# Final normalisation pass: output stores moved from the scalar engine's queue to the sync engine's, and pair indices loaded for two groups at a time

A Trainium2 kernel in raw Bass, reviewed for correctness before it was run.

## The reference

~~~python
import numpy as np
import jax
import jax.numpy as jnp
def _softmax(x, axis=-1):
    return jax.nn.softmax(x, axis=axis)
def _gelu(x):
    return jax.nn.gelu(x, approximate=True)
def _silu(x):
    return jax.nn.silu(x)
def _sigmoid(x):
    return jax.nn.sigmoid(x)
def _layernorm(x, axis=-1, eps=1e-05):
    m = jnp.mean(x, axis=axis, keepdims=True)
    v = jnp.var(x, axis=axis, keepdims=True)
    return (x - m) / jnp.sqrt(v + eps)
def _scatter_add(tgt, idx, src, axis=0):
    return tgt.at[idx].add(src)
def _segment_sum(src, seg, n):
    return jax.ops.segment_sum(src, seg, n)
kernel_name = 'mk_gnn_resnorm_d1_gnn_r32_f652a3'
def setup_inputs(seed: int=0):
    np.random.seed(seed)
    _w = jnp.asarray
    def _rec_inputs():
        import jax
        import jax.numpy as jnp
        _gk = jax.random.key(seed)
        x = -0.0005121 + 1.001 * jax.random.normal(jax.random.fold_in(_gk, 1), (50000, 64), jnp.float32)
        src = jax.random.randint(jax.random.fold_in(_gk, 2), (50000,), 0, 50000, jnp.int32)
        dst = jnp.minimum((50000 * jax.random.uniform(jax.random.fold_in(_gk, 3), (50000,)) ** 2.0).astype(jnp.int32), 49999)
        _o = jnp.argsort(dst, stable=True)
        src = src[_o]
        dst = dst[_o]
        return (x, src, dst)
    x, src, dst = _rec_inputs()
    def _L0_gnn_setup():
        import jax, jax.numpy as jnp
        import numpy as np
        N = 50000
        E = 25000
        D = 64
        L = 3
        def _edge_conv(x, src, dst, w1, bb1, w2, bb2):
            xi = x[dst]
            xj = x[src]
            m = jnp.concatenate([xi, xj - xi], axis=-1)
            h = jax.nn.relu(m @ w1 + bb1) @ w2 + bb2
            agg = jax.ops.segment_sum(h, dst, num_segments=N)
            cnt = jax.ops.segment_sum(jnp.ones((dst.shape[0],), h.dtype), dst, num_segments=N)
            return agg / jnp.maximum(cnt, 1.0)[:, None]
        key = jax.random.key(seed)
        k_x, k_e, k_w1, k_w2 = jax.random.split(key, 4)
        s = 0.05
        x = jax.random.normal(k_x, (N, D), jnp.float32)
        edge_index = jax.random.randint(k_e, (2, E), 0, N)
        W1 = jax.random.normal(k_w1, (L, 2 * D, 4 * D), jnp.float32) * s
        b1 = jnp.zeros((L, 4 * D), jnp.float32)
        W2 = jax.random.normal(k_w2, (L, 4 * D, D), jnp.float32) * s
        b2 = jnp.zeros((L, D), jnp.float32)
        return {'x': x, 'edge_index': edge_index, 'W1': W1, 'b1': b1, 'W2': W2, 'b2': b2}
    _L0_gnn_all = _L0_gnn_setup()
    _L0_gnn_in = {k: v for k, v in _L0_gnn_all.items() if k in ('W1', 'b1', 'W2', 'b2')}
    del _L0_gnn_all
    return {'x': x, 'src': src, 'dst': dst, 'L0_gnn_W1': _L0_gnn_in['W1'], 'L0_gnn_b1': _L0_gnn_in['b1'], 'L0_gnn_W2': _L0_gnn_in['W2'], 'L0_gnn_b2': _L0_gnn_in['b2']}
def reference(x, src, dst, L0_gnn_W1, L0_gnn_b1, L0_gnn_W2, L0_gnn_b2):
    import jax
    import jax.numpy as jnp
    def _L0_gnn_ref(x, edge_index, W1, b1, W2, b2):
        import jax, jax.numpy as jnp
        import numpy as np
        N = 50000
        E = 25000
        D = 64
        L = 3
        def _edge_conv(x, src, dst, w1, bb1, w2, bb2):
            xi = x[dst]
            xj = x[src]
            m = jnp.concatenate([xi, xj - xi], axis=-1)
            h = jax.nn.relu(m @ w1 + bb1) @ w2 + bb2
            agg = jax.ops.segment_sum(h, dst, num_segments=N)
            cnt = jax.ops.segment_sum(jnp.ones((dst.shape[0],), h.dtype), dst, num_segments=N)
            return agg / jnp.maximum(cnt, 1.0)[:, None]
        src = edge_index[0]
        dst = edge_index[1]
        for l in range(L):
            x = _edge_conv(x, src, dst, W1[l], b1[l], W2[l], b2[l])
            if l < L - 1:
                x = jax.nn.relu(x)
        return x
    edge_index = jnp.stack([src, dst])
    x = _layernorm(x + _L0_gnn_ref(x, edge_index, L0_gnn_W1, L0_gnn_b1, L0_gnn_W2, L0_gnn_b2), axis=-1)
    return x
_drawn_inputs = setup_inputs
def setup_inputs(seed=0):
    import zlib
    import numpy as np
    out = dict(_drawn_inputs(seed))
    spreads = {'L0_gnn_b1': (0.0, 0.1), 'L0_gnn_b2': (0.0, 0.1)}
    factors = {'L0_gnn_W1': 2.722}
    for name, (base, spread) in spreads.items():
        noise = np.random.default_rng([zlib.crc32(name.encode()), seed]).standard_normal(out[name].shape)
        drawn = base * np.exp(spread * noise) if base else spread * noise
        out[name] = jnp.asarray(drawn.astype(out[name].dtype))
    for name, factor in factors.items():
        out[name] = (out[name] * factor).astype(out[name].dtype)
    return out
~~~

## The kernel before

This version passed the check below.

Parts that the change does not touch are left out, as marked.

~~~python
from contextlib import ExitStack
import concourse.bass as bass
from concourse import mybir
F32 = mybir.dt.float32
BF16 = mybir.dt.bfloat16
I32 = mybir.dt.int32
I16 = mybir.dt.int16
U8 = mybir.dt.uint8
ALU = mybir.AluOpType
ACT = mybir.ActivationFunctionType
AX = mybir.AxisListType
P = 128
N = 50000
E = 50000
D = 64
HID = 256
HH = HID // P
L = 3
T = 4
G = T * P
NG = -(-max(N, E) // G)
R = NG * G
ZERO_ROW = R
W = D + 2
PITCH = 2 * D + 2
COUNT = D
SLOTS = 4
EPS = 1e-5
XT_SLOTS = 7
XT_ROUNDS = NG // XT_SLOTS
CHUNK = R // XT_ROUNDS
OH = 8
OH_ROUNDS = NG * T // OH
def uses(k):
    return -(-(NG - k) // SLOTS)
def program(nc, x, src, dst, dst_next, dst_prev, dst_line, dst_line_back, w1, b1, w2, b2, out):
    ctx = ExitStack()
    with ctx:
        def sb(name, shape, dt=F32):
            return ctx.enter_context(nc.sbuf_tensor(name, shape, dt))
        def ps(name, shape):
            return ctx.enter_context(nc.psum_tensor(name, shape, F32))
        def sem(name):
            return ctx.enter_context(nc.semaphore(name))
        def sems(name, n):
            return [sem(f"{name}{k}") for k in range(n)]
        node_table = nc.dram_tensor("node_table", [R, W], F32).ap()
        xi_rows = nc.dram_tensor("xi_rows", [R, D], F32).ap()
        edge_rows = [nc.dram_tensor(f"edge_rows{l}", [R + 1, D if l < L - 1 else 2 * D], F32).ap() for l in range(L)]
        goes_on = nc.dram_tensor("goes_on", [2, R], U8).ap()
        def by_group(table):
            return table[0:R, :].rearrange("(g p t) d -> g p (t d)", p=P, t=T)
        ident = sb("ident", [P, P])
        before = sb("before", [P, NG])
        iota_lo = sb("iota_lo", [P, G], I16)
        iota_hi = sb("iota_hi", [P, NG])
        w1_sb = sb("w1_sb", [P, L, HID])
        w1b_low = sb("w1b_low", [D, L, HID])
        w2_sb = sb("w2_sb", [P, L, HH, D + 1])
        b1_sb = sb("b1_sb", [P, L * HH])
        b2_sb = sb("b2_sb", [D + 1, L])
        eps = sb("eps", [P, 1])
        src_i = sb("src_i", [P, NG * T], I32)
        dst_i = sb("dst_i", [P, NG * T], I32)
        dst_row = sb("dst_row", [P, NG * T], I32)
# ... lines 66 to 78 left out
        made_all = sb("made_all", [P, SLOTS * T * 2 * D])
        made = [made_all[:, k * T * 2 * D:(k + 1) * T * 2 * D] for k in range(SLOTS)]
        oh_lo = made_all[:, :].bitcast(BF16).rearrange("p (a t g) -> p a t g", a=2, t=OH // 2)
        zeros16 = sb("zeros16", [P, G], BF16)
# ... lines 83 to 90 left out
        before_scale = sb("before_scale", [P, NG * 2])
        pair_row = sb("pair_row", [P, NG * 2], I32)
        xt = [sb(f"xt{k}", [P, T, W]) for k in range(XT_SLOTS)]
        idx = [sb(f"idx{k}", [P, T], I32) for k in range(SLOTS)]
        rows = [sb(f"rows{k}", [P, T, PITCH]) for k in range(SLOTS)]
        flat = [r[:, :, :].rearrange("p t w -> p (t w)") for r in rows]
# ... lines 97 to 110 left out
        back_ps = ps("back_ps", [P, T, P])
        count_ps = hidden_ps[0][0:NG, 0, :]
        prefix_ps = hidden_ps[0][0:NG, 1, 0:1]
        facts_ps = [bank.rearrange("p (t h) -> p t h", t=T)[:, :, 0:NG] for bank in
                    (hidden_ps[1][:, 0, :], hidden_ps[1][:, 1, :], feat_ps[0][:, :], feat_ps[1][:, :])]
        dst_in = sem("dst_in")
        edges_in = sem("edges_in")
        weights_in = sem("weights_in")
        zero_row_in = sem("zero_row_in")
        constants = sem("constants")
        index_made = sem("index_made")
        parts_cut = sem("parts_cut")
        parts_made = sem("parts_made")
        weights_made = sem("weights_made")
        zeros_made = sem("zeros_made")
        onehot_made = sem("onehot_made")
        onehot_used = sem("onehot_used")
        counted = sem("counted")
        totals_made = sem("totals_made")
        prefixed = sem("prefixed")
        upto_step = sem("upto_step")
        facts_turned = sem("facts_turned")
        place_made = sem("place_made")
        facts_made = sem("facts_made")
        xt_loaded = sems("xt_loaded", XT_SLOTS)
        xt_filled = sem("xt_filled")
        xt_stored = sems("xt_stored", XT_SLOTS)
        line_in = sem("line_in")
        line_compared = sem("line_compared")
        line_stored = sem("line_stored")
        runs_in = sem("runs_in")
        run_end_made = sem("run_end_made")
        idx_loaded = sems("idx_loaded", SLOTS)
        pairs_loaded = sems("pairs_loaded", 2 * SLOTS)
        gathered = sems("gathered", SLOTS)
        near_loaded = sems("near_loaded", SLOTS)
        xi_stored = sems("xi_stored", SLOTS)
        turned = sem("turned")
        places_kept = sem("places_kept")
        feat_copied = sem("feat_copied")
        feat_filled = sem("feat_filled")
        hidden_made = sem("hidden_made")
        hidden_kept = sem("hidden_kept")
        value_made = sem("value_made")
        value_kept = sem("value_kept")
        summed = sem("summed")
        half_back = sem("half_back")
        back = sem("back")
        inv_step = sem("inv_step")
        rows_made = sem("rows_made")
        made_stored = sems("made_stored", SLOTS)
        behind_row_in = sem("behind_row_in")
        carried = sem("carried")
        behind_made = sem("behind_made")
        first_made = sem("first_made")
        pairs_added = sem("pairs_added")
        centred = sem("centred")
        cen_made = sem("cen_made")
        squared = sem("squared")
        root_made = sem("root_made")
        inv_made = sem("inv_made")
        passed = {e.engine: sem(name) for name, e in
                  (("passed_pool", nc.gpsimd), ("passed_sp", nc.sync), ("passed_dve", nc.vector), ("passed_pe", nc.tensor))}
        block = ctx.enter_context(nc.Block())
        def wait(eng, semaphore, value):
            if not isinstance(value, int) or value > 0:
                eng.wait_ge(semaphore, value)
        def exists(n):
            return not isinstance(n, int) or 0 <= n < NG
        def over_groups(eng, step, lag=0, first=1, size=SLOTS):
            for i in range(first):
                for k in range(size):
                    step(i, k)
            with eng.Fori(first, NG // size) as i:
                for k in range(size):
                    step(i, k)
            for n in range(NG // size * size, NG + lag):
                step(n // size, n % size)
        def wait_alone(eng, semaphore, value):
            wait(eng, semaphore, value)
            if not isinstance(value, int):
                eng.sem_inc(passed[eng.engine], 1)
        def slot_of(k, lag):
            return (k - lag) % SLOTS
        def slot_uses(i, k, lag):
            return i if k >= lag else i - 1
        assert SLOTS == 4
        def place_of(l, n):
            return NG - 1 - n if l == 1 else n
        def cols(n):
            return bass.ds(n * T, T)
        def edge_range(l, n):
            return (same_run_back if l == 1 else same_run)[:, bass.ds(n * G, G)]
        def along(l, ap):
            return ap[:, ::-1] if l == 1 else ap
        @block.sync
        def _(sp):
            sp.dma_start(dst_i[:, :], dst).then_inc(dst_in, 16)
            for a, ap in enumerate((dst_line, dst_line_back)):
                sp.dma_start(line[:, a, :], bass.AP(ap.tensor, 0, [[G, NG], [1, G + 1]])).then_inc(line_in, 16)
            sp.wait_ge(index_made, 1)
            sp.wait_ge(edges_in, 48)
            def first(i, k):
                n = i * SLOTS + k
                if exists(n):
                    wait(sp, xi_stored[k], 16 * i)
                    sp.dma_start(idx[k][:, :], dst_row[:, cols(n)]).then_inc(idx_loaded[k], 16)
                if exists(n - 2):
                    s = slot_of(k, 2)
                    sp.wait_ge(gathered[s], 16 * T * (slot_uses(i, k, 2) + 1))
                    if isinstance(n, int) and n - 2 + SLOTS >= NG:
                        sp.dma_start(idx[s][:, :], src_i[:, cols(s)]).then_inc(idx_loaded[s], 16)
                    sp.dma_start(by_group(xi_rows)[bass.ds(n - 2, 1), :, :].rearrange("a p (t d) -> p (a t) d", t=T),
                                 rows[s][:, :, 0:D]).then_inc(xi_stored[s], 16)
            over_groups(sp, first, lag=2)
            for l in range(L):
                near = by_group(xi_rows if l == 0 else edge_rows[l - 1])
                index = (src_i, end_of, start_of)[l]
                def load_index(i, k):
                    sp.dma_start(idx[k][:, :], index[:, cols(place_of(l, i * SLOTS + k))]).then_inc(idx_loaded[k], 16)
                def load_near(i, k):
                    sp.dma_start(rows[k][:, :, 0:D],
                                 near[bass.ds(place_of(l, i * SLOTS + k), 1), :, :].rearrange("a p (t d) -> p (a t) d", t=T))\
                        .then_inc(near_loaded[k], 16)
                if l == 0:
                    for k in range(SLOTS):
                        sp.wait_ge(xi_stored[k], 16 * uses(k))
                else:
                    if l == 1:
                        sp.wait_ge(places_kept, NG)
                    sp.wait_ge(turned, l * NG)
                    for k in range(SLOTS):
                        load_index(0, k)
                    for k in range(SLOTS):
                        sp.wait_ge(made_stored[k], 16 * uses(k) * l)
                for k in range(SLOTS):
                    load_near(0, k)
                if l == 1:
                    sp.dma_start(same_run[COUNT:COUNT + 1, G:R + G], same_run[COUNT + 1:COUNT + 2, G:R + G])\
                        .then_inc(behind_row_in, 16)
                def load(i, k):
                    if isinstance(i, int) and i == 0:
                        return
                    n = i * SLOTS + k
                    wait_alone(sp, turned, l * NG + n - SLOTS + 1)
                    if l == 0:
                        wait_alone(sp, places_kept, n - SLOTS + 1)
                    load_index(i, k)
                    load_near(i, k)
                over_groups(sp, load)
            def load_pair(i, k):
                n = i * 2 * SLOTS + k
                s, half = k % SLOTS, k // SLOTS
                wait(sp, pairs_added, 2 * (n - 2 * SLOTS + 1))
                if exists(n - SLOTS):
                    sp.dma_start(flat[s][:, T * D:2 * T * D], by_group(x)[bass.ds(n - SLOTS, 1), :, :].rearrange("a p n -> p (a n)"))\
                        .then_inc(near_loaded[s], 16)
                if exists(n):
                    sp.dma_start(idx[s][:, 2 * half:2 * half + 2], pair_row[:, bass.ds(n * 2, 2)]).then_inc(pairs_loaded[k], 16)
            sp.wait_ge(facts_made, 3)
            sp.wait_ge(turned, L * NG)
            over_groups(sp, load_pair, lag=SLOTS, size=2 * SLOTS)
            for k in range(SLOTS):
                sp.wait_ge(made_stored[k], 16 * uses(k) * (L + 1))
        @block.gpsimd
        def _(pool):
            pool.memset(w2_sb[:, :, :, :], 0.0)
            pool.memset(ident[:, :], 0.0)
            pool.memset(before[:, :], 1.0)
            pool.memset(eps[:, :], EPS)
            pool.memset(zeros16[:, :], 0.0)
            pool.iota(iota_lo[:, :], [[1, G]], base=0, channel_multiplier=0, allow_small_or_imprecise_dtypes=True)
            pool.iota(iota_hi[:, :], [[1, NG]], base=0, channel_multiplier=0, allow_small_or_imprecise_dtypes=True)
            pool.drain().then_inc(constants, 1)
            pool.affine_select(out=ident[:, :], in_=ident[:, :], compare_op=ALU.not_equal, fill=1.0,
                               base=0, pattern=[[-1, P]], channel_multiplier=1).then_inc(constants, 1)
            pool.affine_select(out=before[:, :], in_=before[:, :], compare_op=ALU.is_gt, fill=0.0,
                               base=0, pattern=[[1, NG]], channel_multiplier=-1).then_inc(constants, 1)
            def gather(table, turn, ready, places):
                last_row = pool.to_reg(table.shape[0] - 1)
                def step(i, k):
                    if isinstance(i, int) and i == 0:
                        ready(k)
                    wait_alone(pool, idx_loaded[k], 16 * (turn * uses(k) + i + 1))
                    for t in range(T):
                        pool.indirect_dma_start(
                            out=places(k, t), out_offset=None, in_=table,
                            in_offset=bass.IndirectOffsetOnAxis(ap=idx[k][:, t:t + 1], axis=0),
                            bounds_check=last_row).then_inc(gathered[k], 16)
                over_groups(pool, step)
            def gather_pairs(table):
                last_row = pool.to_reg(table.shape[0] - 1)
                def step(i, k):
                    n = i * 2 * SLOTS + k
                    s, half = k % SLOTS, k // SLOTS
                    if isinstance(n, int) and n == 0:
                        edges_ready(L - 1)(0)
                    wait_alone(pool, pairs_loaded[k], 16 * (i + 1))
                    if not isinstance(n, int) or n >= SLOTS:
                        wait_alone(pool, pairs_added, 2 * (n - SLOTS + 1))
                    for a in range(T // 2):
                        pool.indirect_dma_start(
                            out=flat[s][:, a * 2 * D:(a + 1) * 2 * D], out_offset=None, in_=table,
                            in_offset=bass.IndirectOffsetOnAxis(ap=idx[s][:, 2 * half + a:2 * half + a + 1], axis=0),
                            bounds_check=last_row).then_inc(gathered[s], 16)
                over_groups(pool, step, size=2 * SLOTS)
            def nothing(k):
                pass
            def nodes_ready(k):
                if k == 0:
                    for j in range(XT_SLOTS):
                        pool.wait_ge(xt_stored[j], 16 * XT_ROUNDS)
            def edges_ready(l):
                def ready(k):
                    if k == 0:
                        pool.wait_ge(zero_row_in, 16 * L)
                        for j in range(SLOTS):
                            pool.wait_ge(made_stored[j], 16 * uses(j) * (l + 1))
                return ready
            def near_half(k, t):
                return rows[k][:, t, 0:D]
            def far_half(k, t):
                return rows[k][:, t, D:2 * D]
            def far_half_and_places(k, t):
                return rows[k][:, t, D:D + W]
            gather(x, 0, nothing, near_half)
            gather(node_table, 1, nodes_ready, far_half_and_places)
            gather(edge_rows[0], 2, edges_ready(0), far_half)
            gather(edge_rows[1], 3, edges_ready(1), far_half)
            gather_pairs(edge_rows[2])
        @block.tensor
        def _(pe):
            pe.wait_ge(constants, 1)
            pe.matmul(count_ps, zeros16[:, 0:NG], zeros16[:, :], start=True, stop=False)
            with pe.Fori(0, OH_ROUNDS) as i:
                for h in range(2):
                    pe.wait_ge(onehot_made, i * 2 + h + 1)
# ... lines 348 to 361 left out
            for l in range(L):
                at = l * NG
                def stages(i, k):
                    n = i * SLOTS + k
                    if exists(n):
                        pe.wait_ge(gathered[k], 16 * T * ((l + 1) * uses(k) + i + 1))
                        pe.wait_ge(near_loaded[k], 16 * (l * uses(k) + i + 1))
                        wait(pe, feat_copied, at + n - 1)
                        if l:
                            wait(pe, feat_filled, at - NG + n - 1)
                        for t in range(T):
                            last = pe.transpose(feat_ps[k % 2][:, t:G:T], rows[k][:, t, 0:2 * D], ident[:, :])
                        last.then_inc(turned, 1)
                    def first_half_back():
                        if l == L - 1 and exists(n - 4):
                            wait(pe, rows_made, at + n - 4)
                            wait_alone(pe, summed, at + n - 3)
                            for t in range(T):
                                last = pe.transpose(back_ps[:, t, 0:D], sums[k % 2][0:D, 1 + t:G + 1:T], ident[0:D, 0:D])
                            last.then_inc(half_back, 1)
                    draining = isinstance(n, int) and n > NG - 1
                    if not draining:
                        first_half_back()
                    if exists(n - 1):
                        b = (k - 1) % 2
                        pe.wait_ge(feat_copied, at + n)
                        if l:
                            pe.wait_ge(feat_filled, at - NG + n)
                        wait(pe, hidden_kept, 2 * (at + n - 2))
                        for h in range(HH):
                            pe.matmul(hidden_ps[b][:, h, :], w1_sb[:, l, h * P:(h + 1) * P], feat[b][:, :],
                                      start=True, stop=True).then_inc(hidden_made, 1)
                    def sums_back():
                        if l < L - 1 and exists(n - 3):
                            wait(pe, rows_made, at + n - 3)
                            pe.wait_ge(summed, at + n - 2)
                            for t in range(T):
                                last = pe.transpose(back_ps[:, t, 0:D + 1], sums[(k - 3) % 2][0:D + 1, 1 + t:G + 1:T],
                                                    ident[0:D + 1, 0:D + 1])
                            last.then_inc(back, 1)
                        if l == L - 1 and exists(n - 4):
                            wait_alone(pe, half_back, n - 3)
                            wait_alone(pe, summed, at + n - 2)
# ... lines 405 to 407 left out
                    def second_product():
                        if exists(n - 2):
                            b = k % 2
                            width = D + 1 if l < L - 1 else D
                            pe.wait_ge(hidden_kept, 2 * (at + n - 1))
                            wait(pe, value_kept, at + n - 2)
                            for h in range(HH):
                                last = pe.matmul(value_ps[0:width, :], w2_sb[:, l, h, 0:width], hidden[b][:, h, :],
# ... lines 416 to 421 left out
                    else:
                        sums_back()
                        second_product()
                over_groups(pe, stages, lag=3 if l < L - 1 else 4)
        @block.scalar
        def _(act):
# ... lines 428 to 440 left out
            def table(i):
                for k in range(XT_SLOTS):
                    wait(act, xt_stored[k], 16 * i)
                    act.dma_start(xt[k][:, :, 0:D],
                                  by_group(x)[bass.ds(i * XT_SLOTS + k, 1), :, :].rearrange("a p (t d) -> p (a t) d", t=T))\
                        .then_inc(xt_loaded[k], 16)
                if isinstance(i, int) and i == 0:
                    act.wait_ge(line_compared, 2)
                    for a in range(2):
                        act.dma_start(goes_on[a, :].rearrange("(h c) -> h c", c=G), line_on[:, a, :]).then_inc(line_stored, 16)
                    act.wait_ge(line_stored, 32)
                act.dma_start(same_run[0:D + 1, bass.ds(i * CHUNK, CHUNK)],
                              goes_on[0:1, bass.ds(i * CHUNK, CHUNK)].broadcast_to([D + 1, CHUNK])).then_inc(runs_in, 16)
                act.dma_start(same_run[D + 1:P, bass.ds(i * CHUNK + G, CHUNK)],
                              goes_on[0:1, bass.ds(i * CHUNK, CHUNK)].broadcast_to([P - D - 1, CHUNK])).then_inc(runs_in, 16)
                act.dma_start(same_run_back[:, bass.ds(i * CHUNK, CHUNK)],
                              goes_on[1:2, bass.ds(i * CHUNK, CHUNK)].broadcast_to([D + 1, CHUNK])).then_inc(runs_in, 16)
                if isinstance(i, int) and i == 0:
                    act.wait_ge(place_made, 2)
                for k in range(XT_SLOTS):
                    act.wait_ge(xt_loaded[k], 16 * (i + 1))
                    act.activation(xt[k][:, :, D:W].bitcast(I32).rearrange("p t a -> p a t"),
                                   place_t[:, :, bass.ds(i * XT_SLOTS + k, 1), :].rearrange("p a b t -> p a (b t)"),
                                   ACT.Copy).then_inc(xt_filled, 1)
                    act.wait_ge(xt_filled, i * XT_SLOTS + k + 1)
                    act.dma_start(node_table.rearrange("(g p t) d -> g p (t d)", p=P, t=T)[bass.ds(i * XT_SLOTS + k, 1), :, :]
                                  .rearrange("a p n -> p (a n)"),
                                  xt[k][:, :, :].rearrange("p t d -> p (t d)")).then_inc(xt_stored[k], 16)
# ... lines 469 to 471 left out
            for l in range(L):
                at = l * NG
                def stages(i, k):
                    n = i * SLOTS + k
                    if exists(n):
                        wait(act, hidden_made, 2 * (at + n - 1))
                        act.wait_ge(turned, at + n + 1)
                        p0 = D if l else 0
                        act.activation(feat[k % 2][p0:P, :], feat_ps[k % 2][p0:P, :], ACT.Copy)\
                            .then_inc(feat_copied, 1)
                    if exists(n - 1):
                        b = (k - 1) % 2
                        wait(act, value_made, at + n - 2)
                        for h in range(HH):
                            act.wait_ge(hidden_made, 2 * (at + n - 1) + h + 1)
                            act.activation(hidden[b][:, h, :], hidden_ps[b][:, h, :], ACT.Relu,
                                           bias=b1_sb[:, l * HH + h:l * HH + h + 1]).then_inc(hidden_kept, 1)
                    def keep_value():
                        if exists(n - 2):
                            b = k % 2
                            width = D + 1 if l < L - 1 else D
                            wait(act, summed, at + n - 3)
                            act.wait_ge(value_made, at + n - 1)
                            act.activation(value[b][0:width, :], value_ps[0:width, :], ACT.Identity,
                                           bias=b2_sb[0:width, l:l + 1]).then_inc(value_kept, 1)
                    draining = isinstance(n, int) and n > NG - 1
                    if draining:
                        keep_value()
                    if l == L - 1 and exists(n - 4):
                        wait(act, made_stored[k], 16 * (l * uses(k) + slot_uses(i, k, 4)))
                        act.wait_ge(back, at + n - 3)
                        act.activation(made[k][:, :], back_ps[:, :, :].rearrange("p t d -> p (t d)"), ACT.Copy)\
                            .then_inc(rows_made, 1)
                    if not draining:
                        keep_value()
                    lag = 3 if l < L - 1 else 4
                    if exists(n - lag):
                        s, width = slot_of(k, lag), edge_rows[l].shape[1]
                        act.wait_ge(rows_made, at + n - lag + 1)
                        act.dma_start(by_group(edge_rows[l])[bass.ds(place_of(l, n - lag), 1), :, :].rearrange("a p n -> p (a n)"),
                                      made[s][:, 0:T * width]).then_inc(made_stored[s], 16)
                over_groups(act, stages, lag=3 if l < L - 1 else 4)
            def norm(i, k):
                n = i * SLOTS + k
                if exists(n):
                    wait(act, inv_made, n - 3)
                    act.wait_ge(centred, n + 1)
                    for t in range(T):
                        wait(act, squared, T * n + t)
                        act.activation(sq[:, :], res[k][:, t, :], ACT.Square, bias=neg_mean[k][:, t:t + 1],
                                       accum_out=var[k][:, 0, t:t + 1]).then_inc(squared, 1)
                    act.wait_ge(squared, T * (n + 1))
                    act.activation(var[k][:, 1, :], var[k][:, 0, :], ACT.Sqrt, bias=eps[:, :], scale=1.0 / D)\
                        .then_inc(root_made, 1)
                if exists(n - 3):
                    s = slot_of(k, 3)
                    act.wait_ge(rows_made, L * NG + n - 2)
                    act.dma_start(by_group(out)[bass.ds(n - 3, 1), :, :].rearrange("a p n -> p (a n)"),
                                  made[s][:, 0:T * D]).then_inc(made_stored[s], 16)
            over_groups(act, norm, lag=3)
        @block.vector
        def _(dve):
            dve.memset(b2_sb[D:D + 1, :], 1.0).then_inc(weights_made, 1)
            dve.wait_ge(dst_in, 16)
            dve.tensor_scalar(dst_row[:, :], dst_i[:, :], N - 1, None, ALU.min).then_inc(index_made, 1)
            dve.tensor_scalar(hi_i[:, :], dst_i[:, :], 9, None, ALU.logical_shift_right).then_inc(parts_cut, 1)
            dve.tensor_scalar(lo_i[:, :], dst_i[:, :], G - 1, None, ALU.bitwise_and).then_inc(parts_cut, 1)
            dve.wait_ge(parts_cut, 2)
            dve.tensor_copy(hi[:, :], hi_i[:, :]).then_inc(parts_made, 1)
            dve.tensor_copy(lo[:, :], lo_i[:, :]).then_inc(parts_made, 1)
            dve.wait_ge(line_in, 32)
            for a in range(2):
                dve.tensor_tensor(line_on[:, a, :], line[:, a, 1:G + 1], line[:, a, 0:G], ALU.is_equal).then_inc(line_compared, 1)
            dve.wait_ge(edges_in, 48)
            for a in range(2):
                dve.tensor_tensor(run_end[:, a, :], dst_i[:, :], dst_nb[:, a, :], ALU.not_equal).then_inc(run_end_made, 1)
            dve.wait_ge(constants, 1)
            dve.wait_ge(parts_made, 2)
            q = OH // 2
            def onehot(i):
                for h in range(2):
                    wait(dve, onehot_used, i * 2 + h - 1)
                    dve.tensor_tensor(oh_hi[:, h, :, :], iota_hi[:, :].unsqueeze(1).broadcast_to([P, q, NG]),
                                      hi[:, bass.ds(i * OH + h * q, q)].unsqueeze(2).broadcast_to([P, q, NG]),
                                      ALU.is_equal)
                    for t in range(q):
                        last = dve.tensor_scalar(oh_lo[:, h, t, :], iota_lo[:, :], lo[:, bass.ds(i * OH + h * q + t, 1)],
                                                 None, ALU.is_ge)
                    last.then_inc(onehot_made, 1)
            onehot(0)
            with dve.Fori(1, OH_ROUNDS) as i:
                onehot(i)
            dve.wait_ge(counted, 1)
# ... lines 565 to 571 left out
            dve.wait_ge(upto_step, 3)
            for a, (first, off) in enumerate(((1, -1.0), (0, 0.0))):
                dve.scalar_tensor_tensor(facts[:, a, :], upto[:, first:first + G], off - ZERO_ROW, has[:, :],
                                         ALU.add, ALU.mult).then_inc(upto_step, 1)
            for a in range(2):
# ... lines 577 to 595 left out
            dve.tensor_copy(before_scale.rearrange("p (h t) -> p t h", t=2), facts_ps[3][:, 1:T:2, :])
            dve.tensor_scalar(pair_row.rearrange("p (h t) -> p t h", t=2), facts_ps[3][:, 0:T:2, :], float(ZERO_ROW), None,
                              ALU.add).then_inc(facts_made, 1)
            dve.wait_ge(weights_in, 16 * (2 + L + 2))
# ... lines 600 to 602 left out
            for l in range(L):
                at = l * NG
                def stages(i, k):
                    n = i * SLOTS + k
                    if exists(n) and l == 0:
                        dve.wait_ge(gathered[k], 16 * T * (uses(k) + i + 1))
                        dve.tensor_copy(end_of[:, cols(n)], rows[k][:, :, 2 * D].bitcast(I32))
                        dve.tensor_copy(start_of[:, cols(n)], rows[k][:, :, 2 * D + 1].bitcast(I32)).then_inc(places_kept, 1)
                    if exists(n) and l:
                        wait(dve, hidden_made, 2 * (at + n - 1))
                        dve.wait_ge(turned, at + n + 1)
                        wait(dve, feat_filled, at - NG + n)
                        carry = 0.0 if isinstance(n, int) and n == 0 else along(l, feat[(k - 1) % 2][0:D, :])[:, G - 1:G]
                        dve.tensor_tensor_scan(along(l, feat[k % 2][0:D, :]), edge_range(l, n)[0:D, :],
                                               along(l, feat_ps[k % 2][0:D, :]), carry, ALU.mult, ALU.add)\
                            .then_inc(feat_filled, 1)
                    if l < L - 1 and exists(n - 3):
                        b, s = (k - 3) % 2, slot_of(k, 3)
                        m = n - 3
                        g = place_of(l, m)
# ... lines 623 to 627 left out
                        dve.wait_ge(inv_step, 2 * (at + m) + 2)
                        wait(dve, made_stored[s], 16 * (l * uses(s) + slot_uses(i, k, 3)))
                        dve.scalar_tensor_tensor(made[s][:, 0:T * D].rearrange("p (t d) -> p t d", t=T), back_ps[:, :, 0:D], 0.0,
                                                 inv[b][:, 1, :].unsqueeze(2).broadcast_to([P, T, D]), ALU.max, ALU.mult)\
                            .then_inc(rows_made, 1)
                    m = n - 2
                    b = k % 2
                    start = isinstance(m, int) and m == 0
                    if l < L - 1 and exists(m):
                        wait(dve, back, at + m - 1)
                        dve.wait_ge(value_kept, at + m + 1)
                        wait(dve, summed, at + m)
                        carry = 0.0 if start else along(l, sums[1 - b][0:D + 1, 1:G + 1])[:, G - 1:G]
                        dve.tensor_tensor_scan(along(l, sums[b][0:D + 1, 1:G + 1]), edge_range(l, m)[0:D + 1, :],
# ... lines 642 to 666 left out
                over_groups(dve, stages, lag=3, first=2 if l == 0 else 1)
            def norm(i, k):
                n = i * SLOTS + k
                if exists(n):
                    dve.wait_ge(gathered[k], 16 * T * (L + 1) * uses(k) + 16 * (T // 2) * (i + 1))
                    dve.wait_ge(near_loaded[k], 16 * (L * uses(k) + i + 1))
                    xs = [flat[k][:, (T + t) * D:(T + t + 1) * D] for t in range(T)]
                    own = [flat[k][:, (t // 2) * 2 * D:(t // 2) * 2 * D + D] for t in range(T)]
# ... lines 675 to 692 left out
                if exists(n):
                    dve.wait_ge(first_made, T * n + 2)
                    for t in (0, 2):
                        dve.scalar_tensor_tensor(res[k][:, t, :], ahead[t], before_scale[:, bass.ds(n * 2 + t // 2, 1)],
                                                 res[k][:, t, :], ALU.mult, ALU.add, accum_out=total_of[k][:, t:t + 1])\
                            .then_inc(pairs_added, 1)
                if exists(n - 2):
                    dve.wait_ge(inv_made, n - 1)
                    dve.wait_ge(cen_made, n - 1)
                    dve.wait_ge(made_stored[s], 16 * (L * uses(s) + slot_uses(i, k, 2)))
                    dve.tensor_tensor(made[s][:, 0:T * D].rearrange("p (t d) -> p t d", t=T), cen[s][:, :, :],
                                      var[s][:, 2, :].unsqueeze(2).broadcast_to([P, T, D]), ALU.mult).then_inc(rows_made, 1)
                if exists(n):
                    dve.wait_ge(pairs_added, 2 * n + 2)
                    dve.wait_ge(first_made, T * (n + 1))
                    dve.tensor_scalar(neg_mean[k][:, :], total_of[k][:, :], -1.0 / D, None, ALU.mult)\
                        .then_inc(centred, 1)
            over_groups(dve, norm, lag=2)
def kernel(x, src, dst, L0_gnn_W1, L0_gnn_b1, L0_gnn_W2, L0_gnn_b2):
# ... lines 712 to 736 left out
    args = [nc.dram_tensor(name, a.shape, mybir.dt.from_np(a.dtype), kind="ExternalInput").ap()
            for name, a in arrays.items()]
    out = nc.dram_tensor("out_dram", (R, D), F32, kind="ExternalOutput").ap()
# ... lines 740 to 743 left out
~~~

## The change

The last pass gathers run-end rows, adds the residual, normalises and stores the result. The change takes the output stores off the scalar engine, so that it only squares and takes roots. The sync engine issues those stores in its own loop, `STORE_LAG` steps behind. It also fetches the pair indices for two groups in one four-column DMA into the existing `idx` slots, which halves these loads and frees the eight `pairs_loaded` semaphores.

~~~diff
--- before.py
+++ after.py
@@ -28,8 +28,9 @@
 EPS = 1e-5
 XT_SLOTS = 7
 XT_ROUNDS = NG // XT_SLOTS
 CHUNK = R // XT_ROUNDS
+STORE_LAG = 2 * SLOTS + 3
 OH = 8
 OH_ROUNDS = NG * T // OH
 def uses(k):
     return -(-(NG - k) // SLOTS)
@@ -140,9 +141,8 @@
         line_stored = sem("line_stored")
         runs_in = sem("runs_in")
         run_end_made = sem("run_end_made")
         idx_loaded = sems("idx_loaded", SLOTS)
-        pairs_loaded = sems("pairs_loaded", 2 * SLOTS)
         gathered = sems("gathered", SLOTS)
         near_loaded = sems("near_loaded", SLOTS)
         xi_stored = sems("xi_stored", SLOTS)
         turned = sem("turned")
@@ -257,20 +257,27 @@
                         wait_alone(sp, places_kept, n - SLOTS + 1)
                     load_index(i, k)
                     load_near(i, k)
                 over_groups(sp, load)
-            def load_pair(i, k):
+            def load_and_store(i, k):
                 n = i * 2 * SLOTS + k
-                s, half = k % SLOTS, k // SLOTS
-                wait(sp, pairs_added, 2 * (n - 2 * SLOTS + 1))
+                if exists(n - 2 * SLOTS):
+                    sp.wait_ge(pairs_added, 2 * (n - 2 * SLOTS + 1))
                 if exists(n - SLOTS):
+                    s = k % SLOTS
                     sp.dma_start(flat[s][:, T * D:2 * T * D], by_group(x)[bass.ds(n - SLOTS, 1), :, :].rearrange("a p n -> p (a n)"))\
                         .then_inc(near_loaded[s], 16)
-                if exists(n):
-                    sp.dma_start(idx[s][:, 2 * half:2 * half + 2], pair_row[:, bass.ds(n * 2, 2)]).then_inc(pairs_loaded[k], 16)
+                if k % 2 == 0 and exists(n - 2):
+                    s = (k - 2) % (2 * SLOTS) // 2
+                    sp.dma_start(idx[s][:, :], pair_row[:, bass.ds((n - 2) * 2, T)]).then_inc(idx_loaded[s], 16)
+                if exists(n - STORE_LAG):
+                    s = (k - STORE_LAG) % SLOTS
+                    sp.wait_ge(rows_made, L * NG + n - STORE_LAG + 1)
+                    sp.dma_start(by_group(out)[bass.ds(n - STORE_LAG, 1), :, :].rearrange("a p n -> p (a n)"),
+                                 made[s][:, 0:T * D]).then_inc(made_stored[s], 16)
             sp.wait_ge(facts_made, 3)
             sp.wait_ge(turned, L * NG)
-            over_groups(sp, load_pair, lag=SLOTS, size=2 * SLOTS)
+            over_groups(sp, load_and_store, lag=STORE_LAG, first=2, size=2 * SLOTS)
             for k in range(SLOTS):
                 sp.wait_ge(made_stored[k], 16 * uses(k) * (L + 1))
         @block.gpsimd
         def _(pool):
@@ -301,18 +308,19 @@
             def gather_pairs(table):
                 last_row = pool.to_reg(table.shape[0] - 1)
                 def step(i, k):
                     n = i * 2 * SLOTS + k
-                    s, half = k % SLOTS, k // SLOTS
+                    s, at = k % SLOTS, k % 2 * 2
                     if isinstance(n, int) and n == 0:
                         edges_ready(L - 1)(0)
-                    wait_alone(pool, pairs_loaded[k], 16 * (i + 1))
+                    if k % 2 == 0:
+                        wait_alone(pool, idx_loaded[k // 2], 16 * ((L + 1) * uses(k // 2) + i + 1))
                     if not isinstance(n, int) or n >= SLOTS:
                         wait_alone(pool, pairs_added, 2 * (n - SLOTS + 1))
                     for a in range(T // 2):
                         pool.indirect_dma_start(
                             out=flat[s][:, a * 2 * D:(a + 1) * 2 * D], out_offset=None, in_=table,
-                            in_offset=bass.IndirectOffsetOnAxis(ap=idx[s][:, 2 * half + a:2 * half + a + 1], axis=0),
+                            in_offset=bass.IndirectOffsetOnAxis(ap=idx[k // 2][:, at + a:at + a + 1], axis=0),
                             bounds_check=last_row).then_inc(gathered[s], 16)
                 over_groups(pool, step, size=2 * SLOTS)
             def nothing(k):
                 pass
@@ -522,14 +530,9 @@
                                        accum_out=var[k][:, 0, t:t + 1]).then_inc(squared, 1)
                     act.wait_ge(squared, T * (n + 1))
                     act.activation(var[k][:, 1, :], var[k][:, 0, :], ACT.Sqrt, bias=eps[:, :], scale=1.0 / D)\
                         .then_inc(root_made, 1)
-                if exists(n - 3):
-                    s = slot_of(k, 3)
-                    act.wait_ge(rows_made, L * NG + n - 2)
-                    act.dma_start(by_group(out)[bass.ds(n - 3, 1), :, :].rearrange("a p n -> p (a n)"),
-                                  made[s][:, 0:T * D]).then_inc(made_stored[s], 16)
-            over_groups(act, norm, lag=3)
+            over_groups(act, norm)
         @block.vector
         def _(dve):
             dve.memset(b2_sb[D:D + 1, :], 1.0).then_inc(weights_made, 1)
             dve.wait_ge(dst_in, 16)
~~~

## The check

The check is the build for the chip, then a run in the instruction-level simulator with its race detector on. The run must end, and the outputs must be finite and agree with the reference within bounds. The ways it can end:

A. it passes
B. a data race: two accesses to the same memory (SBUF, PSUM or DRAM) that nothing orders, a PSUM bank conflict among them
C. a semaphore race: a wait that different increments can meet, or an increment or clear that is not ordered with a wait and can change what the wait sees
D. deadlock or hang: instructions wait on each other for ever, whether the build finds the cycle, the simulator stops, or the run times out
E. NaN or inf turns up in an output or on the way
F. wrong values: finite, but they differ from the reference by more than the check allows
G. a read of memory that was never written or still holds another tile's data, or an access out of bounds
H. the build refuses the kernel: no space, an operand or instruction that the hardware rules do not allow, or a check of the builder such as low-precision accumulation
I. the chip stops the program with an error

## The review, before the run

Constants: NG = 98, SLOTS = 4, L = 3, STORE_LAG = 11, and `uses` = 25, 25, 24, 24.

**Loop ranges.** `load_and_store` unrolls n = 0..15, loops n = 16..95, and drains n = 96..108. `exists` is always true for a symbolic n. With `first=2` the smallest symbolic `n - STORE_LAG` is 5, and the largest group touched in the loop is 93, so nothing leaves its range. The drain stores group 97 at n = 108. The last index load is at n = 98, for groups 96 and 97, from `pair_row` columns 192..195 of 196.

**Index slots.** SP writes `idx[(k - 2) % (2 * SLOTS) // 2]`, which is pair number modulo 4. Pool reads `idx[k // 2]` at columns `at + a`, which is 0,1 for an even group and 2,3 for an odd one. These match `pair_row`'s two columns per group.

**`idx_loaded` counts.** The four earlier turns leave exactly 4·uses loads per slot, counting the `src_i` loads at the end of `first` and the skipped i = 0 of layer 0. There are 49 pair loads: 13 on slot 0 and 12 on each other slot. Pool's last wait on slot 0 is 16·(100 + 12 + 1), and exactly 113 loads are issued. On slot 3 it is 16·(96 + 12), again exact.

**Reuse of `idx`.** At step n SP overwrites the slot of groups n-10 and n-9 after waiting for `pairs_added` of group n-8. DVE reached that group only after waiting on `gathered` for the two older ones. Those gathers followed Pool's `idx_loaded` wait. The first reuse is covered by `sp.wait_ge(turned, L * NG)`. Two loads on one `idx_loaded` are therefore never in flight together, which is the hazard the Trainium skill's "DMA: Bandwidth & Descriptors" page describes for a shared semaphore. Odd groups have no index wait of their own, but follow the even group's wait in Pool program order.

**The x loads.** The `pairs_added` threshold is unchanged at 2·(n-7). `near_loaded` has the same reuse distance as before.

**`made` and `made_stored`.** DVE writes group m after `made_stored` shows the store of m-4. SP stores m after `rows_made` reaches L·NG + m + 1. Increments now come from ACT's queue in the layers and from SP's queue here. `edges_ready(L - 1)` makes Pool wait for all layer stores before the first pair gather, so the producers are ordered. The final SP wait, 16·uses·4, is exact.

**Deadlock.** DVE step d needs x from SP step d+4, and the index from step d+2 or d+1. SP steps before d+4 wait at most for the pairs of d-5 and for `rows_made` of d-8, which DVE signals at steps d-5 and d-6. For `rows_made` of d-2, DVE needs the store of d-6 at SP step d+5. That step needs pairs of d-3 and `rows_made` of d-6. DVE adds group d's pairs earlier in step d, so both conditions are met. Pool needs only pairs of d-4. No cycle remains, and the drain follows the same arithmetic.

**Least trusted place.** ACT's removed `rows_made` wait also ordered ACT's next reuse of a slot behind DVE's read of `cen` and `var[s][:, 2, :]` four groups earlier. ACT writes only `var` planes 0 and 1. Plane 1's reuse is still guarded by `wait(act, inv_made, n - 3)`. ACT also waits for `centred` of n, which DVE issues after the older `rows_made` operation. The code already relies on in-order completion within DVE, as in `last.then_inc(onehot_made, 1)`. ACT's reads of `res` finish before `root_made`, on which the inverse depends. DVE waits for `inv_made` and `cen_made` of n-2 before it moves on to overwrite `res`. The lines of DVE's norm that are left out are unchanged, but cannot be checked here.

**Build and numerics.** Shapes match: [P, 4] to [P, 4], and the same store as before. Each new SP wait precedes one DMA, a form already used. No arithmetic changes.

Chances: A 0.88, B 0.04, C 0.03, D 0.02, E 0.00, F 0.01, G 0.01, H 0.01, I 0.00.

Forecast: A

## The result

The version passed the check.

## An earlier try

An earlier version of this change deadlocked:

~~~text
DeadlockException: Deadlock detected!
simulate(): machine quiescent with 5 timeline(s) still parked — deadlock:
  core 0 I-4583: parked on SemWait { wait: SyncWait { sync_type: semaphore, id: 97, ant_name: Some("barrier_Pool_Activation_PE_DVE_SP_release"), wait_mode: sem_ge_imm, wait_value: Some(1), wait_reg: None }, receive_overhead_ns: 4 }
  core 0 I-4585: parked on SemWait { wait: SyncWait { sync_type: semaphore, id: 97, ant_name: Some("barrier_Pool_Activation_PE_DVE_SP_release"), wait_mode: sem_ge_imm, wait_value: Some(1), wait_reg: None }, receive_overhead_ns: 12 }
  core 0 I-4587: parked on SemWait { wait: SyncWait { sync_type: semaphore, id: 97, ant_name: Some("barrier_Pool_Activation_PE_DVE_SP_release"), wait_mode: sem_ge_imm, wait_value: Some(1), wait_reg: None }, receive_overhead_ns: 11 }
  core 0 I-4591: parked on SemWait { wait: SyncWait { sync_type: semaphore, id: 96, ant_name: Some("barrier_Pool_Activation_PE_DVE_SP_gather"), wait_mode: sem_ge_imm, wait_value: Some(4), wait_reg: None }, receive_overhead_ns: 8 }
[cut]
~~~

From that version to this one:

~~~diff
--- before.py
+++ after.py
@@ -254,19 +254,20 @@
                     n = i * SLOTS + k
                     wait_alone(sp, turned, l * NG + n - SLOTS + 1)
                     if l == 0:
                         wait_alone(sp, places_kept, n - SLOTS + 1)
                     load_index(i, k)
                     load_near(i, k)
                 over_groups(sp, load)
             def load_and_store(i, k):
                 n = i * 2 * SLOTS + k
-                wait(sp, pairs_added, 2 * (n - 2 * SLOTS + 1))
+                if exists(n - 2 * SLOTS):
+                    sp.wait_ge(pairs_added, 2 * (n - 2 * SLOTS + 1))
                 if exists(n - SLOTS):
                     s = k % SLOTS
                     sp.dma_start(flat[s][:, T * D:2 * T * D], by_group(x)[bass.ds(n - SLOTS, 1), :, :].rearrange("a p n -> p (a n)"))\
                         .then_inc(near_loaded[s], 16)
                 if k % 2 == 0 and exists(n - 2):
                     s = (k - 2) % (2 * SLOTS) // 2
                     sp.dma_start(idx[s][:, :], pair_row[:, bass.ds((n - 2) * 2, T)]).then_inc(idx_loaded[s], 16)
                 if exists(n - STORE_LAG):
                     s = (k - STORE_LAG) % SLOTS
~~~

## Which parts matter

Each of these was run through the same check:

- the change without its part at lines 526 to 531 (from `if exists(n - 3):`) of the kernel before: failed with a data race ("RaceCondition: Single-core race (core 0) / WRITE(out_dram) without proper synchronization with prior op WRITE(out_dram) that updates made_stored0 to 1216, but this WRITE only waited on made_stored0 >= 1200. Both are SDMA packets (numbered per (queue, engine) ring, over the whole run, in the order their producers registered them): prior is packets on HWDGE queue of SP (qSPDynamicHW) engines 0,1,2,3,4,5,6,7,8,9,10,11,12,13,14,15 (#801 on engine 0); current is packets on HWDGE queue of Activation (qActDynamicHW) engines 0,1,2,3,4,5,6,7,8,9,10,11,12,13,14,15")

## Why

The riskiest place proved to be the tail of SP's loop. `over_groups(sp, load_and_store, lag=STORE_LAG, ...)` now runs to step n = 108, since NG is 98 and `STORE_LAG` is 11. The old loop had lag 4 and ended at n = 101, where its threshold `2 * (n - 2 * SLOTS + 1)` was 188.

DVE raises `pairs_added` twice per group, for `t in (0, 2)`, so the total is 196. DVE's own wait `2 * n + 2` agrees with that count.

The earlier try kept `wait(sp, pairs_added, 2 * (n - 2 * SLOTS + 1))` at every step. Step 105 asks for 196 and passes; step 106 asks for 198, which no increment can reach. In SP's program that wait stands before the stores of groups 95, 96 and 97. DVE needs only SP's stores up to group 93 to finish, so the other engines can reach the end barrier.

The message fits: three timelines are parked on the barrier's release and one on its gather with `wait_value: Some(4)`. The fifth line is cut, so SP's wait is not printed. The repair changes only that wait. `if exists(n - 2 * SLOTS)` drops it for n = 106 to 108 and otherwise leaves the same thresholds.

The loop's start holds through `first=2`. A symbolic n begins at 16, so `n - STORE_LAG` begins at 5. With `first=1` it would begin at -3 while `exists` returns true for a symbolic n (not run).

Reuse of an index slot rests on the shift in `pair_row[:, bass.ds((n - 2) * 2, T)]`. At step n SP overwrites the indices of groups n-10 and n-9, and it has already waited for the pairs of group n-8. Loading groups n and n+1 at step n would overwrite n-8 and n-7 with only n-8 covered, a race (not run).

The counts meet. Four earlier turns leave 100 loads on `idx_loaded[0]` and 13 pair loads follow. Pool's last wait there is for 113 loads.

The lag must fit between two waits:
- DVE makes the row of m at its step m+2, which needs x from SP step m+6, so the lag must be at least 6.
- DVE at step d needs the store of d-6. SP issues it after waiting for the pairs of group d-14+`STORE_LAG`, and DVE has added only those up to d, so the lag must be at most 14.

Eleven lies inside. Both bounds come from the printed lines; no other lag was run.

The removal of ACT's store is needed with the addition of SP's. With ACT's block kept, the run failed on two writes of `out_dram`. The SP write takes `made_stored0` to 1216, and the ACT write had waited only for 1200, which is 16·25·3, the layers' stores alone.

The evidence does not isolate the index-slot change, and some of DVE's norm is not printed. That ACT needs no replacement for its removed `rows_made` wait rests on the pass with the race detector on and on the lines that are visible.

## On a chip

Whether moving the stores saves time is not shown: the Trainium skill's "DMA: Bandwidth & Descriptors" page says DMAs from SP and ACT run on the same 16 engines and interleave, so the move by itself gains no DMA bandwidth; what it takes off ACT is the issue time and the wait on `rows_made`. No run on a chip is shown.

## The review in hindsight

The forecast of A was right. The deciding steps were the deadlock paragraph, which placed SP's steps d+4 and d+5 against DVE's step d, and the exact counts on `idx_loaded`.

One real gap remains. "The `pairs_added` threshold is unchanged at 2·(n-7)" was accepted without asking what it becomes in the longer drain, and "the drain follows the same arithmetic" closed the matter. The review had listed the drain as n = 96..108. At n = 106 the formula gives 198 against 196 increments, which is the count that stopped the earlier try. The guard `if exists(n - 2 * SLOTS)` is what saves this version, and the review never names it.

The place named as least trusted, ACT's removed `rows_made` wait, brought no failure.

## What to carry to other kernels

When a software-pipelined loop gets a larger lag, evaluate every wait in its body, for each slot, at the last drain step where it still runs, and compare it with the total number of increments. A wait that was reachable with the old lag can exceed the total with the new one, and then the engine parks for ever. When a store moves to another engine, check that the old store is gone: two queues writing the same part of an output with nothing to order them is a race even if the bytes agree.
